# A change to a kernel

A Trainium2 kernel in raw Bass. Each change is traced through the code before it is run; then its result is given, and at the end why.

## The inputs

The reference program's inputs, by name, type and shape:

~~~text
x: float32 [2, 128, 256]
ctx_1024: float32 [2, 2048, 128]
mask_BxS2_bf1: bool [2, 2048]
L0_xattn_Wq: float32 [256, 2048]
L0_xattn_Wk: float32 [128, 1024]
L0_xattn_Wv: float32 [128, 1024]
L0_xattn_Wo: float32 [2048, 256]
L0_attn_in_proj_w: float32 [1288, 256]
L0_attn_conv_w: float32 [768, 1, 4]
L0_attn_conv_b: float32 [768]
L0_attn_A_log: float32 [8]
L0_attn_D: float32 [8]
L0_attn_dt_bias: float32 [8]
L0_attn_norm_w: float32 [512]
L0_attn_out_proj_w: float32 [256, 512]
L0_ffn_gate_w: float32 [16, 256]
L0_ffn_w1: float32 [16, 256, 176]
L0_ffn_w2: float32 [16, 176, 256]
L0_ffn_sw1: float32 [1, 256, 176]
L0_ffn_sw2: float32 [1, 176, 256]
~~~

## The kernel

This version passes the check below. Parts that the changes do not touch are left out, as marked.

~~~python
from contextlib import ExitStack
import concourse.bass as bass
from concourse import mybir
ALU = mybir.AluOpType
ACT = mybir.ActivationFunctionType
AX_X = mybir.AxisListType.X
F32 = mybir.dt.float32
F32R = mybir.dt.float32r
BF16 = mybir.dt.bfloat16
U8 = mybir.dt.uint8
P = 128
B = 2
D = 256
KT = D // P
S = 2048
ST = S // P
BANK = 512
NB = S // BANK
NKV = 8
SCALE = float(P) ** -0.5
MASKED = -1e30
DI = 512
NH = 8
HD = DI // NH
C = P // 2
NX = 6
NI = 2 * DI + 2 * P + NH
CW = 4
WARM_START, WARM_SSM, WARM_CONV, WARM_EXPERTS = 20, 32, 20, 24
E = 16
H = 176
NM = 24
G = 4
TPB = 4
LAG = 2
NPK = NM + LAG
PART = 32
W3 = 3 * PART
N_VEC = 2
EPS = 1e-5
def cross_attention_ssm_moe(nc, x, ctx, ctx_t, mask, wqk, wvo, win_t, small_by_row, small_by_head, wout_t, w_packs,
                            expert_rows, out):
    with ExitStack() as stack:
        def sem(name):
            return stack.enter_context(nc.semaphore(name))
        def psum(name, shape):
            return stack.enter_context(nc.psum_tensor(name, shape, F32))
        def sbuf_in(scope):
            return lambda name, shape, dt=F32: scope.enter_context(nc.sbuf_tensor(name, shape, dt))
        sc_ps = psum("sc_ps", [P, NB, BANK])
        tr_ps = psum("tr_ps", [P, 2, BANK])
        pv_ps = psum("pv_ps", [P, BANK])
        misc_ps = psum("misc_ps", [P, BANK])
        keep = sbuf_in(stack)
        x_sb = keep("x_sb", [P, B, D])
        ident = keep("ident", [P, P])
        after = keep("after", [P, P])
        after_in = keep("after_in", [P, P])
        upto = keep("upto", [P, P])
        upto_c = keep("upto_c", [P, C])
        win = keep("win", [P, KT, NI])
        by_row = keep("by_row", [P, NX * CW + NX + DI // P + KT * E])
        by_head = keep("by_head", [P, 3, NH])
        a_rate = keep("a_rate", [P, NH])
        any_valid = keep("any_valid", [P, B])
        stats = keep("stats", [P, B, 6])
# ... lines 67 to 114 left out
        l_sb = sbuf_in(late)
        x1 = l_sb("x1", [P, B, D])
        xn2 = l_sb("xn2", [P, B, D])
        x2T = l_sb("x2T", [P, KT, B * P])
        wout = l_sb("wout", [P, DI // P, D])
        conv = l_sb("conv", [P, NX, B, P])
        xc = l_sb("xc", [P, NX, B, P])
        dtv = l_sb("dtv", [P, 14, B, NH])
        dt = l_sb("dt", [P, B, NH])
        a_dt = l_sb("a_dt", [P, B, NH])
# ... lines 125 to 127 left out
        bc = l_sb("bc", [P, B, P])
        bc_in = l_sb("bc_in", [P, B, P])
        mT = l_sb("mT", [P, B, NH, P])
        xdt = l_sb("xdt", [P, B, NH, HD])
        xd = l_sb("xd", [P, B, NH, HD])
        xq = l_sb("xq", [P, B, 2, NH, HD])
        y_off = l_sb("y_off", [P, B, NH, HD])
        y_add = l_sb("y_add", [P, B, NH, HD])
        sz = l_sb("sz", [P, B, DI])
        y1 = l_sb("y1", [P, B, DI])
        y2 = l_sb("y2", [P, B, DI])
# ... lines 139 to 143 left out
        x2 = l_sb("x2", [P, B, D])
        xn3 = l_sb("xn3", [P, B, D])
# ... lines 146 to 152 left out
        pairs = l_sb("pairs", [P, B * G, 6])
        gsum = l_sb("gsum", [P, B, G])
        low_g = l_sb("low_g", [P, G, G])
        low_e = l_sb("low_e", [P, E, E])
        cmp_g = l_sb("cmp_g", [P, 3, B, G, G])
        rank_g = l_sb("rank_g", [P, B, G])
        sel_g = l_sb("sel_g", [P, B, G])
        cand = l_sb("cand", [P, B, E])
        cmp_e = l_sb("cmp_e", [P, 3, B, E, E])
        rank_e = l_sb("rank_e", [P, B, E])
        sel_e = l_sb("sel_e", [P, B, E])
        wsel = l_sb("wsel", [P, B, E])
        wsum = l_sb("wsum", [P, B])
# ... lines 166 to 176 left out
        hc_lo = l_sb("hc_lo", [P, 4, B * P], F32R)
        res = l_sb("res", [P, B, D])
        late.close()
        cut = [0, NX * CW, NX * CW + NX, NX * CW + NX + DI // P, NX * CW + NX + DI // P + KT * E]
        convw = by_row[:, cut[0]:cut[1]].rearrange("p (j w) -> p j w", w=CW)
        convb, normw = by_row[:, cut[1]:cut[2]], by_row[:, cut[2]:cut[3]]
        gate = by_row[:, cut[3]:cut[4]].rearrange("p (k e) -> p k e", e=E)
        alog, dskip, dtb = (by_head[:, k] for k in range(3))
        x_in, mask_in, vec_in, rows_in = sem("x_in"), sem("mask_in"), sem("vec_in"), sem("rows_in")
        ctxT_in = [sem(f"ctxT_in{b}") for b in range(B)]
        ctx_in = [sem(f"ctx_in{b}") for b in range(B)]
# ... lines 188 to 190 left out
        const_set, const_ok, split_hi, split_lo = sem("const_set"), sem("const_ok"), sem("split_hi"), sem("split_lo")
# ... lines 192 to 203 left out
        dt_ps, dt_abs, dt_exp, dt_one, dt_ln, a_ok = sem("dt_ps"), sem("dt_abs"), sem("dt_exp"), sem("dt_one"), sem("dt_ln"), sem("a_ok")
        xbc_ps, tap0, taps, xc_ok, z_ps, sz_ok = sem("xbc_ps"), sem("tap0"), sem("taps"), sem("xc_ok"), sem("z_ps"), sem("sz_ok")
        steps0_ok, steps1_ok, seg_ps, decay_ok = sem("steps0_ok"), sem("steps1_ok"), sem("seg_ps"), sem("decay_ok")
        ends_ps, ends_ok, xq_ok, off_ps = sem("ends_ps"), sem("ends_ok"), sem("xq_ok"), sem("off_ps")
        g_ps, bc_ok, bcin_ok, xh_ps, xdt_ok, mT_ok = sem("g_ps"), sem("bc_ok"), sem("bcin_ok"), sem("xh_ps"), sem("xdt_ok"), sem("mT_ok")
        ssm_ps, y2_ok, sq_ok, ss_ok, rinv_ok = sem("ssm_ps"), sem("y2_ok"), sem("sq_ok"), sem("ss_ok"), sem("rinv_ok")
        yT_ps, yT_ok, o_ps, x2_ok = sem("yT_ps"), sem("yT_ok"), sem("o_ps"), sem("x2_ok")
        dve_step = sem("dve_step")
        order_set, order_ok = sem("order_set"), sem("order_ok")
        gate_ps, sg_ok, comb_ok, combT_ps, combT_ok = sem("gate_ps"), sem("sg_ok"), sem("comb_ok"), sem("combT_ps"), sem("combT_ok")
        x3hi_ok, x3_ok, packhi_ok, pack_ok = sem("x3hi_ok"), sem("x3_ok"), sem("packhi_ok"), sem("pack_ok")
        h_ps, c_ps, h_act, hc_ok, hchi_ok, h_ok = sem("h_ps"), sem("c_ps"), sem("h_act"), sem("hc_ok"), sem("hchi_ok"), sem("h_ok")
# ... lines 216 to 243 left out
            def refill(r, k):
                sp.wait_ge(pack_ok, TPB * r + (k + 1 - TPB))
                sp.dma_start(packs[:, k], w_packs[TPB * r + k]).then_inc(packs_in[k], 16)
# ... lines 247 to 256 left out
        def _(pool):
# ... lines 258 to 268 left out
            def split_wqk(i):
                pool.wait_ge(wqk_in, 16 * i + 16)
                pool.wait_ge(qk_ps, i)
                pool.tensor_tensor(wqk_hi[:], wqk_sb[:], zero[:].broadcast_to(list(wqk_sb.shape)), ALU.add).then_inc(wqk_high, 1)
                pool.wait_ge(wqk_high, i + 1)
                pool.tensor_tensor(wqk_lo[:], wqk_sb[:], wqk_hi[:].bitcast(F32), ALU.subtract).then_inc(wqk_split, 1)
            def split_wvo(i, first):
                pool.wait_ge(wvo_in, 16 * i + 16)
                if not first:
                    pool.wait_ge(fold_ps, i)
                pool.tensor_tensor(wvo_hi[:], wvo_sb[:], zero[:].broadcast_to(list(wvo_sb.shape)), ALU.add).then_inc(wvo_high, 1)
                pool.wait_ge(wvo_high, i + 1)
                pool.tensor_tensor(wvo_lo[:], wvo_sb[:], wvo_hi[:].bitcast(F32), ALU.subtract).then_inc(wvo_split, 1)
# ... lines 282 to 303 left out
            def low_fold(i):
                pool.wait_ge(foldraw_ok, i)
                pool.tensor_tensor(fold_lo[:], fold_raw[:], fold_hi[:].bitcast(F32), ALU.subtract).then_inc(fold_ok, 1)
            def add_y(p, pp):
                pool.wait_ge(y_read, p + 2)
                for h in range(2):
                    pool.wait_ge(y_ok, 2 * p + h + 1)
                    pool.tensor_tensor(yacc[:, pp], yacc[:, pp], y_new[:, h], ALU.add).then_inc(y_ok, 1)
# ... lines 312 to 322 left out
            pool.wait_ge(var_ok, 2)
            pool.tensor_tensor(rstd[:], vare[:], mhalf[:], ALU.pow).then_inc(rstd_ok, 1)
            pool.memset(low_g[:], 1.0).then_inc(order_set, 1)
            pool.memset(low_e[:], 1.0).then_inc(order_set, 1)
            pool.memset(comb3[:], 0.0).then_inc(order_set, 1)
            pool.wait_ge(a_ok, 1)
            pool.tensor_tensor(steps[:, 1], a_dt[:, 1].unsqueeze(2).broadcast_to([P, NH, C]),
                               upto_c[:].unsqueeze(1).broadcast_to([P, NH, C]), ALU.mult).then_inc(steps1_ok, 1)
            pool.wait_ge(order_set, 3)
            pool.memset(comb3[:, :, E], 1.0).then_inc(order_ok, 1)
            pool.affine_select(out=low_g[:], in_=low_g[:], compare_op=ALU.is_gt, fill=0.0, base=0,
                               pattern=[[1, G], [-1, G]], channel_multiplier=0).then_inc(order_ok, 1)
            pool.affine_select(out=low_e[:], in_=low_e[:], compare_op=ALU.is_gt, fill=0.0, base=0,
                               pattern=[[1, E], [-1, E]], channel_multiplier=0).then_inc(order_ok, 1)
            pool.wait_ge(vec_in, 16 * N_VEC)
            pool.wait_ge(wout_in, 16)
            for j in range(DI // P):
                pool.tensor_scalar(wout[:, j], wout[:, j], normw[:, j:j + 1], 1.0, ALU.mult, ALU.mult).then_inc(wout_ok, 1)
            pool.wait_ge(ends_ok, 1)
            for b in range(B):
                pool.wait_ge(xdt_ok, b + 1)
                for c in range(2):
                    rows_c = slice(0, (c + 1) * C)
# ... lines 346 to 348 left out
            def low_pack(p, k):
                pool.wait_ge(packhi_ok, p + 1)
                pool.tensor_tensor(packs_lo[:, k], packs[:, k], packs_hi[:, k].bitcast(F32), ALU.subtract).then_inc(pack_ok, 1)
# ... lines 352 to 362 left out
        def pair_of(u):
            return u // 2
        @block.tensor
        def _(pe):
            def turn_tokens(src, done):
                for k in range(KT):
                    for b in range(B):
                        last = nc.tensor.transpose(tr_ps[:, 0, (k * B + b) * P:(k * B + b + 1) * P],
                                                   src[:, b, k * P:(k + 1) * P], ident[:])
                last.then_inc(done, 1)
            def split_products(dst, w_hi, w_lo, x_hi, x_lo, begins, ends):
                nc.tensor.matmul(dst, w_hi, x_hi, start=begins, stop=False)
                nc.tensor.matmul(dst, w_hi, x_lo, start=False, stop=False)
                return nc.tensor.matmul(dst, w_lo, x_hi, start=False, stop=ends)
            def project_q():
                for h in range(2):
                    for k in range(KT):
                        w, ts = slice(k * 2 * P + h * P, k * 2 * P + (h + 1) * P), slice(k * B * P, (k + 1) * B * P)
                        last = split_products(misc_ps[:, h * B * P:(h + 1) * B * P], wqk_hi[:, w], wqk_lo[:, w],
                                              xnT_hi[:, ts], xnT_lo[:, ts], k == 0, k == KT - 1)
                last.then_inc(q_ps, 1)
            def fold_k():
                split_products(misc_ps[:], wqk_hi[:, KT * 2 * P:], wqk_lo[:, KT * 2 * P:], qT_hi[:], qT_lo[:],
                               True, True).then_inc(qk_ps, 1)
            def fold_v():
                split_products(misc_ps[:], wvo_hi[:, 0:P], wvo_lo[:, 0:P], wvo_hi[:, P:], wvo_lo[:, P:],
                               True, True).then_inc(fold_ps, 1)
            def unit_scores(n, b, h, first):
                cols = slice(h * B * P + b * P, h * B * P + (b + 1) * P)
                for j in range(NB):
                    if not first:
                        pe.wait_ge(masked, 4 * n + (j - 3))
                    js = slice(j * BANK, (j + 1) * BANK)
                    nc.tensor.matmul(sc_ps[:, j], qk_hi[:, cols], ctxT_hi[b][:, js], start=True, stop=False)
                    nc.tensor.matmul(sc_ps[:, j], qk_hi[:, cols], ctxT_lo[b][:, js], start=False, stop=False)
                    nc.tensor.matmul(sc_ps[:, j], qk_lo[:, cols], ctxT_hi[b][:, js],
                                     start=False, stop=True).then_inc(scores, 1)
# ... lines 400 to 409 left out
            def pair_pv(pp, t):
                nc.tensor.matmul(pv_ps[:], ctx_hi[pp][:, t], pt[pp][:, t], start=(t == 0), stop=False)
                last = nc.tensor.matmul(pv_ps[:, 0:2 * P], ctx_lo[pp][:, t], pt[pp][:, t, 0:2 * P],
                                        start=False, stop=(t == ST - 1))
                if t == ST - 1:
                    last.then_inc(pv, 1)
            def pair_y():
                for h in range(2):
                    ts, ds = slice(h * P, (h + 1) * P), slice(h * D, (h + 1) * D)
                    last = split_products(misc_ps[:, ds], outT_hi[:, ts], outT_lo[:, ts], fold_hi[:, ds], fold_lo[:, ds],
                                          True, True)
                last.then_inc(y_ps, 1)
# ... lines 422 to 475 left out
            def keep_clock(bank, turns):
                for n in range(turns):
                    nc.tensor.transpose(bank[:, 0:P], ident[:], ident[:])
# ... lines 479 to 526 left out
                                                win[:, k, DI + j * P:DI + (j + 1) * P], x2T[:, k],
                                                start=(k == 0), stop=(k == KT - 1))
                last.then_inc(xbc_ps, 1)
            for b in range(B):
                for k in range(KT):
                    last = nc.tensor.matmul(sc_ps[:, 3] if b == 0 else pv_ps[:], x2T[:, k, b * P:(b + 1) * P],
                                            win[:, k, 0:DI], start=(k == 0), stop=(k == KT - 1))
                last.then_inc(z_ps, 1)
                if b == 0:
                    pe.wait_ge(const_ok, 8)
                    pe.wait_ge(a_ok, 1)
                    for k, tri in enumerate((after, after_in, upto)):
                        last = nc.tensor.matmul(tr_ps[:, 1, k * B * NH:(k + 1) * B * NH], tri[:],
                                                a_dt[:].rearrange("p b h -> p (b h)"), start=True, stop=True)
                    last.then_inc(ends_ps, 1)
                    pe.wait_ge(steps0_ok, 1)
                else:
                    pe.wait_ge(steps1_ok, 1)
                    pe.wait_ge(ends_ok, 1)
                nc.tensor.matmul(tr_ps[:, b], after_in[:], steps[:, b].rearrange("p h t -> p (h t)"),
                                 start=True, stop=True).then_inc(seg_ps, 1)
            pe.wait_ge(dt_abs, 1)
            keep_clock(misc_ps, WARM_CONV)
            pe.wait_ge(xc_ok, 1)
            for b in range(B):
                last = nc.tensor.matmul(misc_ps[:, b * P:(b + 1) * P], xc[:, 4, b], xc[:, 5, b], start=True, stop=True)
            last.then_inc(g_ps, 1)
            pe.wait_ge(xc_ok, 3)
            for b in range(B):
                for j in range(4):
                    last = nc.tensor.transpose(sc_ps[:, b, j * P:(j + 1) * P], xc[:, j, b], ident[:])
                last.then_inc(xh_ps, 1)
            for b in range(B):
                pe.wait_ge(bc_ok, 1)
                pe.wait_ge(sz_ok, b + 1)
                for c in range(2):
                    pe.wait_ge(xq_ok, 2 * b + c + 1)
                    rows_c = slice(0, (c + 1) * C)
                    last = nc.tensor.matmul((sc_ps[:, 3] if b == 0 else pv_ps[:])[c * C:(c + 1) * C],
                                            bc[rows_c, b, c * C:(c + 1) * C],
                                            xq[rows_c, b, c].rearrange("p h d -> p (h d)"), start=True, stop=True)
                last.then_inc(off_ps, 1)
                pe.wait_ge(mT_ok, b + 1)
                for h in range(NH):
                    last = nc.tensor.matmul((sc_ps[:, 2] if b == 0 else misc_ps[:])[:, h * HD:(h + 1) * HD], mT[:, b, h], xdt[:, b, h],
                                            start=True, stop=True)
                last.then_inc(ssm_ps, 1)
            for b in range(B):
                pe.wait_ge(y2_ok, b + 1)
                if b == 0:
# ... lines 577 to 579 left out
                last.then_inc(yT_ps, 1)
            pe.wait_ge(wout_ok, DI // P)
            for b in range(B):
                pe.wait_ge(yT_ok, b + 1)
# ... lines 584 to 596 left out
            def hidden(m, k):
                pe.wait_ge(pack_ok, m + 1)
                for kt in range(KT):
                    w = slice(kt * P, (kt + 1) * P)
                    last = split_products(sc_ps[:, k, 0:B * P], packs_hi[:, k, w], packs_lo[:, k, w],
                                          x3T_hi[:, kt], x3T_lo[:, kt], kt == 0, kt == KT - 1)
                last.then_inc(h_ps, 1)
# ... lines 604 to 613 left out
            def expert_out(m, k, begins, ends):
                pe.wait_ge(h_ok, m - 1)
                for b in range(B):
                    ts, ks = slice(b * P, (b + 1) * P), (k - LAG) % TPB
                    last = split_products((pv_ps if b == 0 else misc_ps)[:, 0:D], hc_hi[:, ks, ts], hc_lo[:, ks, ts],
                                          packs_hi[:, k, KT * P:], packs_lo[:, k, KT * P:], begins, ends)
                last.then_inc(h_used, 1)
            pe.wait_ge(x2_ok, B)
            pe.wait_ge(x3_ok, 1)
            for k in range(TPB):
                hidden(k, k)
            pe.wait_ge(comb_ok, 1)
            for b in range(B):
                last = nc.tensor.transpose(misc_ps[0:W3, b * P:(b + 1) * P], comb3[:, b], ident[:])
            last.then_inc(combT_ps, 1)
# ... lines 629 to 639 left out
        def _(act):
            def split_high(dst, src, arrived):
                act.wait_ge(arrived, 16)
                nc.scalar.copy(dst, src).then_inc(split_hi, 1)
# ... lines 644 to 679 left out
            def divide_y(p, pp):
                act.wait_ge(y_ps, p + 1)
                act.wait_ge(recips, p + 1)
                act.wait_ge(y_ok, 2 * p + 1)
                for h in range(2):
                    last = nc.scalar.activation(y_new[:, h], misc_ps[:, h * D:(h + 1) * D], ACT.Copy, scale=rz[:, pp, h:h + 1])
                last.then_inc(y_read, 1)
            def high_outT(p):
                act.wait_ge(pv_read, p + 1)
                nc.scalar.copy(outT_hi[:], outT[:]).then_inc(outThi_ok, 1)
            def high_parts(m, mu):
                for g in range(4):
                    act.wait_ge(turned, 4 * m + (g + 1))
                    nc.scalar.copy(pt[mu // 2][:, 4 * g:4 * g + 4, (mu % 2) * P:(mu % 2 + 1) * P],
                                   tr_ps[:, g % 2].rearrange("p (s t) -> p s t", s=4)).then_inc(turned_hi, 1)
            def exponentials(n, u):
                act.wait_ge(negmax, n + 1)
                nc.scalar.activation(probs[:, u % 2], probs[:, u % 2], ACT.Exp, bias=nmax[:, u % 2:u % 2 + 1], scale=1.0,
                                     accum_out=zsum[:, u:u + 1]).then_inc(exps, 1)
# ... lines 699 to 719 left out
            act.wait_ge(vec_in, 16 * N_VEC)
            nc.scalar.activation(a_rate[:], alog, ACT.Exp).then_inc(ahead_exp, 1)
            act.wait_ge(xnT_ps, 2)
            nc.scalar.copy(x2T[:].rearrange("p k t -> p (k t)"), tr_ps[:, 0]).then_inc(xnT_ok, 1)
            act.wait_ge(dt_abs, 1)
            nc.scalar.activation(dtv[:, 4], dtv[:, 3], ACT.Exp).then_inc(dt_exp, 1)
            def first_tap(order, c):
                act.wait_ge(xbc_ps, order + 1)
                for j in (2 * c, 2 * c + 1):
                    last = nc.scalar.activation(conv[:, j], sc_ps[:, c].rearrange("p (j b t) -> p j b t", j=2, b=B)[:, j % 2],
                                                ACT.Identity, bias=convb[:, j:j + 1], scale=convw[:, j, CW - 1:CW])
                last.then_inc(tap0, 1)
            first_tap(0, 2)
            act.wait_ge(dt_one, 1)
            nc.scalar.activation(dtv[:, 8], dtv[:, 5], ACT.Ln).then_inc(dt_ln, 1)
            first_tap(1, 0)
            first_tap(2, 1)
            act.wait_ge(ends_ps, 1)
            nc.scalar.activation(ends[:].rearrange("p k b h -> p (k b h)"), tr_ps[:, 1, 0:3 * B * NH], ACT.Exp).then_inc(ends_ok, 1)
            for b in range(B):
                act.wait_ge(seg_ps, b + 1)
                nc.scalar.activation(decay[:, b].rearrange("p h t -> p (h t)"), tr_ps[:, b], ACT.Exp).then_inc(decay_ok, 1)
            for order, c in enumerate((2, 0, 1)):
                act.wait_ge(taps, 6 * (order + 1))
                nc.scalar.activation(xc[:, 2 * c:2 * c + 2], conv[:, 2 * c:2 * c + 2], ACT.Silu).then_inc(xc_ok, 1)
            for b in range(B):
                act.wait_ge(z_ps, b + 1)
                nc.scalar.activation(sz[:, b], sc_ps[:, 3] if b == 0 else pv_ps[:], ACT.Silu).then_inc(sz_ok, 1)
            def high_pack(p, r, k):
                act.wait_ge(packs_in[k], 16 * r + 16)
                nc.scalar.copy(packs_hi[:, k], packs[:, k]).then_inc(packhi_ok, 1)
            for k in range(TPB):
                high_pack(k, 0, k)
            for b in range(B):
                act.wait_ge(y2_ok, b + 1)
                nc.scalar.activation(ysq[:, b], y2[:, b], ACT.Square, accum_out=ss[:, b:b + 1]).then_inc(sq_ok, 1)
                act.wait_ge(yT_ps, b + 1)
                nc.scalar.copy(yT[:, b].rearrange("p j t -> p (j t)"), tr_ps[:, b]).then_inc(yT_ok, 1)
            act.wait_ge(xnT_ps, 3)
            nc.scalar.copy(x3T[:].rearrange("p k t -> p (k t)"), tr_ps[:, 0]).then_inc(xnT_ok, 1)
            nc.scalar.copy(x3T_hi[:].rearrange("p k t -> p (k t)"), tr_ps[:, 0]).then_inc(x3hi_ok, 1)
            act.wait_ge(gate_ps, 1)
            nc.scalar.activation(sg[:].rearrange("p b e -> p (b e)"), pv_ps[:, 0:B * E], ACT.Sigmoid).then_inc(sg_ok, 1)
            def expert_act(m, k, first):
                act.wait_ge(h_ps, m + 1)
                if not first:
                    act.wait_ge(hc_ok, m - 3)
                nc.scalar.activation(hs[:, k], sc_ps[:, k, 0:B * P], ACT.Silu).then_inc(h_act, 1)
            for k in range(TPB):
                expert_act(k, k, True)
# ... lines 770 to 775 left out
            def expert_step(r, k, more):
                m = TPB * r + k
                expert_act(m, k, False)
                if more:
                    act.wait_ge(h_used, m - 2)
                    high_pack(m + 3, r if k == 0 else r + 1, (k + 3) % TPB)
# ... lines 782 to 787 left out
        def _(dve):
            def measure(src, b, turn):
                nc.vector.bn_stats(stats[:, b], src[:, b]).then_inc(bn_done, 1)
                dve.wait_ge(bn_done, B * (turn - 1) + b + 1)
                nc.vector.bn_aggr(mv[:, b], stats[:, b]).then_inc(mv_ok, 1)
            def normalise(dst, src, turn, first=0):
                for b in range(first, B):
                    measure(src, b, turn)
                dve.wait_ge(mv_ok, B * turn)
                nc.vector.tensor_scalar(vare[:], mv[:, :, 1], EPS, None, ALU.add).then_inc(var_ok, 1)
                dve.wait_ge(rstd_ok, turn)
                for b in range(B):
                    nc.vector.tensor_scalar(dst[:, b], src[:, b], mv[:, b, 0:1], rstd[:, b:b + 1],
                                            ALU.subtract, ALU.mult).then_inc(xn_ok, 1)
            def low_context(half):
                dve.wait_ge(split_T0, 1)
                cols = slice(half * S // 2, (half + 1) * S // 2)
                nc.vector.tensor_tensor(ctxT_lo[0][:, cols], ctxT_raw[0][:, cols], ctxT_hi[0][:, cols].bitcast(F32),
                                        ALU.subtract).then_inc(split_T0, 1)
            def penalties(b):
                nc.vector.tensor_scalar(pen[:, b], mask_u8[:, b], -1.0, -MASKED, ALU.add, ALU.mult).then_inc(pen_ok, 1)
                dve.wait_ge(pen_ok, b + 1)
            def valid(n, u):
                dve.wait_ge(negmax, n + 1)
                nc.vector.tensor_scalar(any_valid[:, u // 2:u // 2 + 1], nmax[:, u % 2:u % 2 + 1], -MASKED / 2, None,
                                        ALU.is_lt).then_inc(any_ok, 1)
            def take_outT(p):
                dve.wait_ge(pv, p + 1)
                nc.vector.tensor_reduce(outT[:], pv_ps[:].rearrange("p (z t) -> p t z", z=2), AX_X, ALU.add).then_inc(pv_read, 1)
            def take_y(p, pp):
                dve.wait_ge(y_ps, p + 1)
                dve.wait_ge(recips, p + 1)
                for h in range(2):
                    dve.wait_ge(y_ok, 2 * p + h + 1)
                    nc.vector.scalar_tensor_tensor(out=yacc[:, pp], in0=misc_ps[:, h * D:(h + 1) * D], scalar=rz[:, pp, h:h + 1],
                                                   in1=yacc[:, pp], op0=ALU.mult, op1=ALU.add).then_inc(y_ok, 1)
            def low_part(m, mu, g):
                dve.wait_ge(turned_hi, 4 * m + (g + 1))
                c = (mu % 2) * P
                t4 = slice(4 * g, 4 * g + 4)
                nc.vector.tensor_tensor(pt[mu // 2][:, t4, 2 * P + c:3 * P + c], tr_ps[:, g % 2].rearrange("p (s t) -> p s t", s=4),
                                        pt[mu // 2][:, t4, c:c + P].bitcast(F32), ALU.subtract).then_inc(turned_lo, 1)
            def low_copy(lo, src, hi, high, turn, done):
                dve.wait_ge(high, turn)
                nc.vector.tensor_tensor(lo[:], src, hi[:].bitcast(F32), ALU.subtract).then_inc(done, 1)
            def low_q(turn):
                low_copy(qk_lo, misc_ps[:], qk_hi, qkhi_ok, turn, qk_ok)
            def recip(p, pp, units):
                dve.wait_ge(exps, units)
                nc.vector.reciprocal(rz[:, pp], zsum[:, 2 * pp:2 * pp + 2]).then_inc(recips, 1)
# ... lines 838 to 892 left out
            def add_attention(b):
                dve.wait_ge(y_ok, 4 * NKV - 1 + 2 * b)
                nc.vector.scalar_tensor_tensor(out=x1[:, b], in0=yacc[:, b], scalar=any_valid[:, b:b + 1], in1=x_sb[:, b],
                                               op0=ALU.mult, op1=ALU.add).then_inc(x1_ok, 1)
                dve.wait_ge(x1_ok, b + 1)
# ... lines 898 to 906 left out
            def link(ins):
                done[0] += 1
                ins.then_inc(dve_step, 1)
                dve.wait_ge(dve_step, done[0])
# ... lines 911 to 918 left out
            nc.vector.tensor_tensor(nab, neg, pos, ALU.subtract).then_inc(dt_abs, 1)
            def other_taps(order, c):
                dve.wait_ge(tap0, order + 1)
                for n in range(6):
                    j, k = 2 * c + n % 2, n // 2 + 1
                    if n >= 2:
                        dve.wait_ge(taps, 6 * order + n - 1)
                    nc.vector.scalar_tensor_tensor(
                        out=conv[:, j, :, k:], in0=sc_ps[:, c].rearrange("p (j b t) -> p j b t", j=2, b=B)[:, j % 2, :, 0:P - k],
                        scalar=convw[:, j, CW - 1 - k:CW - k], in1=conv[:, j, :, k:], op0=ALU.mult, op1=ALU.add).then_inc(taps, 1)
            other_taps(0, 2)
            dve.wait_ge(dt_exp, 1)
            link(nc.vector.tensor_scalar(u1, e, 1.0, None, ALU.add))
            nc.vector.tensor_scalar(um, u1, -1.0, None, ALU.add).then_inc(dt_one, 1)
            dve.wait_ge(dt_one, 1)
            link(nc.vector.tensor_scalar(one, um, 0.0, None, ALU.is_equal))
# ... lines 935 to 942 left out
            nc.vector.scalar_tensor_tensor(out=a_dt[:], in0=dt[:], scalar=-1.0, in1=a_rate[:].unsqueeze(1).broadcast_to([P, B, NH]),
                                           op0=ALU.mult, op1=ALU.mult).then_inc(a_ok, 1)
            dve.wait_ge(a_ok, 1)
            dve.wait_ge(const_ok, 8)
            nc.vector.tensor_tensor(steps[:, 0], a_dt[:, 0].unsqueeze(2).broadcast_to([P, NH, C]),
                                    upto_c[:].unsqueeze(1).broadcast_to([P, NH, C]), ALU.mult).then_inc(steps0_ok, 1)
            other_taps(1, 0)
            other_taps(2, 1)
            dve.wait_ge(g_ps, 1)
            nc.vector.tensor_copy(bc[:].rearrange("p b t -> p (b t)"), misc_ps[:, 0:B * P]).then_inc(bc_ok, 1)
            dve.wait_ge(bc_ok, 1)
            nc.vector.tensor_tensor(bc_in[:], bc[:], upto[:].unsqueeze(1).broadcast_to([P, B, P]), ALU.mult).then_inc(bcin_ok, 1)
            for b in range(B):
                dve.wait_ge(xh_ps, b + 1)
                heads = sc_ps[:, b].rearrange("p (h d) -> p h d", h=NH)
                nc.vector.tensor_tensor(xdt[:, b], heads, dt[:, b].unsqueeze(2).broadcast_to([P, NH, HD]), ALU.mult).then_inc(xdt_ok, 1)
                link(nc.vector.tensor_tensor(xd[:, b], heads, dskip.unsqueeze(2).broadcast_to([P, NH, HD]), ALU.mult))
                dve.wait_ge(bcin_ok, 1)
                dve.wait_ge(decay_ok, b + 1)
                nc.vector.tensor_tensor(mT[:, b].rearrange("p h (c t) -> p h c t", c=2),
                                        decay[:, b].unsqueeze(2).broadcast_to([P, NH, 2, C]),
                                        bc_in[:, b].rearrange("p (c t) -> p c t", c=2).unsqueeze(1).broadcast_to([P, NH, 2, C]),
                                        ALU.mult).then_inc(mT_ok, 1)
            for b in range(B):
                dve.wait_ge(off_ps, b + 1)
                dve.wait_ge(ends_ok, 1)
                link(nc.vector.tensor_tensor(y_off[:, b], (sc_ps[:, 3] if b == 0 else pv_ps[:]).rearrange("p (h d) -> p h d", h=NH),
                                             ends[:, 2, b].unsqueeze(2).broadcast_to([P, NH, HD]), ALU.mult))
                link(nc.vector.tensor_tensor(y_add[:, b], y_off[:, b], xd[:, b], ALU.add))
                dve.wait_ge(ssm_ps, b + 1)
                link(nc.vector.tensor_tensor(y1[:, b], sc_ps[:, 2] if b == 0 else misc_ps[:], y_add[:, b].rearrange("p h d -> p (h d)"), ALU.add))
                dve.wait_ge(sz_ok, b + 1)
                nc.vector.tensor_tensor(y2[:, b], y1[:, b], sz[:, b], ALU.mult).then_inc(y2_ok, 1)
            dve.wait_ge(sq_ok, B)
            nc.vector.tensor_scalar(sse[:], ss[:], 1.0 / DI, EPS, ALU.mult, ALU.add).then_inc(ss_ok, 1)
            dve.wait_ge(rinv_ok, 1)
            for b in range(B):
                dve.wait_ge(o_ps, b + 1)
                nc.vector.scalar_tensor_tensor(out=x2[:, b], in0=sc_ps[:, b, 0:D], scalar=rinv[:, b:b + 1],
                                               in1=x1[:, b], op0=ALU.mult, op1=ALU.add).then_inc(x2_ok, 1)
            dve.wait_ge(x2_ok, B)
            normalise(xn3, x2, 3)
            dve.wait_ge(x3hi_ok, 1)
            nc.vector.tensor_tensor(x3T_lo[:].rearrange("p k t -> p (k t)"), tr_ps[:, 0],
                                    x3T_hi[:].rearrange("p k t -> p (k t)").bitcast(F32), ALU.subtract).then_inc(x3_ok, 1)
# ... lines 988 to 992 left out
            link(nc.vector.tensor_reduce(gsum[:].rearrange("p b g -> p (b g)"), pairs[:], AX_X, ALU.max))
            def two_best(val, n, low, cmp, rank, sel):
                mine = val[:].unsqueeze(3).broadcast_to([P, B, n, n])
                theirs = val[:].unsqueeze(2).broadcast_to([P, B, n, n])
                link(nc.vector.tensor_tensor(cmp[:, 0], theirs, mine, ALU.is_equal))
                for b in range(B):
                    last = nc.vector.tensor_tensor(cmp[:, 1, b], cmp[:, 0, b], low[:], ALU.mult)
                link(last)
                link(nc.vector.tensor_tensor(cmp[:, 2], theirs, mine, ALU.is_gt))
                link(nc.vector.tensor_tensor(cmp[:, 0], cmp[:, 2], cmp[:, 1], ALU.add))
                link(nc.vector.tensor_reduce(rank[:], cmp[:, 0], AX_X, ALU.add))
                link(nc.vector.tensor_scalar(sel[:], rank[:], 1.5, None, ALU.is_lt))
            dve.wait_ge(order_ok, 3)
            two_best(gsum, G, low_g, cmp_g, rank_g, sel_g)
            link(nc.vector.tensor_tensor(cand[:].rearrange("p b (g k) -> p (b g) k", k=E // G), sg4,
                                         sel_g[:].rearrange("p b g -> p (b g)").unsqueeze(2).broadcast_to([P, B * G, E // G]), ALU.mult))
            two_best(cand, E, low_e, cmp_e, rank_e, sel_e)
            link(nc.vector.tensor_tensor(wsel[:], cand[:], sel_e[:], ALU.mult))
            link(nc.vector.tensor_reduce(wsum[:], wsel[:], AX_X, ALU.add))
            link(nc.vector.tensor_scalar(wsum[:], wsum[:], 1e-20, None, ALU.add))
# ... lines 1013 to 1038 left out
def kernel(x, ctx_1024, mask_BxS2_bf1, L0_xattn_Wq, L0_xattn_Wk, L0_xattn_Wv, L0_xattn_Wo, L0_attn_in_proj_w,
# ... lines 1040 to 1044 left out
    def flat(a):
        return np.ascontiguousarray(np.asarray(a))
# ... lines 1047 to 1061 left out
            expert_rows[part * PART + e, e * H:(e + 1) * H] = 0x3F80
    small_by_row = np.concatenate([
        flat(L0_attn_conv_w).reshape(NX, P, CW).transpose(1, 0, 2).reshape(P, NX * CW), flat(L0_attn_conv_b).reshape(NX, P).T,
        flat(L0_attn_norm_w).reshape(DI // P, P).T, flat(L0_ffn_gate_w).T.reshape(KT, P, E).transpose(1, 0, 2).reshape(P, KT * E),
    ], axis=1)
    small_by_head = np.concatenate([flat(L0_attn_A_log), flat(L0_attn_D), flat(L0_attn_dt_bias)])
    arrays = {
        "x": flat(x), "ctx": ctx, "ctx_t": ctx.transpose(0, 2, 1), "mask": flat(mask_BxS2_bf1).view(np.uint8),
        "wqk": np.concatenate([wq, wk_t], axis=2), "wvo": np.concatenate([wv_t, wo], axis=2),
# ... lines 1071 to 1076 left out
    args = [nc.dram_tensor(name, a.shape, mybir.dt.from_np(a.dtype), kind="ExternalInput").ap() for name, a in arrays.items()]
    out = nc.dram_tensor("out", (B, P, D), F32, kind="ExternalOutput").ap()
# ... lines 1079 to 1081 left out
~~~

## The check

Each version is built for the chip and then run in the instruction-level simulator with its race detector on. The run must end, and the outputs must be finite and agree with the reference within bounds. A version can fail by a data race, a semaphore race, a deadlock, NaN or inf, wrong values, a read of memory that it has not written, or a refusal by the build. The simulator fills memory that was never written with NaN and refuses most reads of bytes that still belong to an earlier tile.

## Change 1, to the kernel above

~~~diff
--- before.py
+++ after.py
@@ -26,7 +26,7 @@
 NX = 6
 NI = 2 * DI + 2 * P + NH
 CW = 4
-WARM_START, WARM_SSM, WARM_CONV, WARM_EXPERTS = 20, 32, 20, 24
+WARM_START, WARM_SSM, WARM_CONV, WARM_EXPERTS, WARM_GATE = 20, 32, 10, 24, 24
 E = 16
 H = 176
 NM = 24
@@ -59,8 +59,8 @@
         upto = keep("upto", [P, P])
         upto_c = keep("upto_c", [P, C])
         win = keep("win", [P, KT, NI])
-        by_row = keep("by_row", [P, NX * CW + NX + DI // P + KT * E])
-        by_head = keep("by_head", [P, 3, NH])
+        by_row = keep("by_row", [P, NX * CW + NX + 2 * (DI // P) + KT * E + E])
+        by_head = keep("by_head", [P, 2, NH])
         a_rate = keep("a_rate", [P, NH])
         any_valid = keep("any_valid", [P, B])
         stats = keep("stats", [P, B, 6])
@@ -129,10 +129,9 @@
         bc_in = l_sb("bc_in", [P, B, P])
         mT = l_sb("mT", [P, B, NH, P])
         xdt = l_sb("xdt", [P, B, NH, HD])
-        xd = l_sb("xd", [P, B, NH, HD])
+        skip = l_sb("skip", [P, DI // P, P])
         xq = l_sb("xq", [P, B, 2, NH, HD])
         y_off = l_sb("y_off", [P, B, NH, HD])
-        y_add = l_sb("y_add", [P, B, NH, HD])
         sz = l_sb("sz", [P, B, DI])
         y1 = l_sb("y1", [P, B, DI])
         y2 = l_sb("y2", [P, B, DI])
@@ -153,13 +152,16 @@
         pairs = l_sb("pairs", [P, B * G, 6])
         gsum = l_sb("gsum", [P, B, G])
         low_g = l_sb("low_g", [P, G, G])
-        low_e = l_sb("low_e", [P, E, E])
         cmp_g = l_sb("cmp_g", [P, 3, B, G, G])
         rank_g = l_sb("rank_g", [P, B, G])
         sel_g = l_sb("sel_g", [P, B, G])
         cand = l_sb("cand", [P, B, E])
-        cmp_e = l_sb("cmp_e", [P, 3, B, E, E])
-        rank_e = l_sb("rank_e", [P, B, E])
+        best = l_sb("best", [P, 2, B])
+        ties = l_sb("ties", [P, 2, B, E])
+        placed = l_sb("placed", [P, 2, B, E])
+        place = l_sb("place", [P, 2, B])
+        picked = l_sb("picked", [P, 2, B, E])
+        others = l_sb("others", [P, B, E])
         sel_e = l_sb("sel_e", [P, B, E])
         wsel = l_sb("wsel", [P, B, E])
         wsum = l_sb("wsum", [P, B])
@@ -177,11 +179,14 @@
         hc_lo = l_sb("hc_lo", [P, 4, B * P], F32R)
         res = l_sb("res", [P, B, D])
         late.close()
-        cut = [0, NX * CW, NX * CW + NX, NX * CW + NX + DI // P, NX * CW + NX + DI // P + KT * E]
+        cut = [0]
+        for width in (NX * CW, NX, DI // P, DI // P, KT * E, E):
+            cut.append(cut[-1] + width)
         convw = by_row[:, cut[0]:cut[1]].rearrange("p (j w) -> p j w", w=CW)
         convb, normw = by_row[:, cut[1]:cut[2]], by_row[:, cut[2]:cut[3]]
-        gate = by_row[:, cut[3]:cut[4]].rearrange("p (k e) -> p k e", e=E)
-        alog, dskip, dtb = (by_head[:, k] for k in range(3))
+        dskip, places = by_row[:, cut[3]:cut[4]], by_row[:, cut[5]:cut[6]]
+        gate = by_row[:, cut[4]:cut[5]].rearrange("p (k e) -> p k e", e=E)
+        alog, dtb = (by_head[:, k] for k in range(2))
         x_in, mask_in, vec_in, rows_in = sem("x_in"), sem("mask_in"), sem("vec_in"), sem("rows_in")
         ctxT_in = [sem(f"ctxT_in{b}") for b in range(B)]
         ctx_in = [sem(f"ctx_in{b}") for b in range(B)]
@@ -209,6 +214,7 @@
         ssm_ps, y2_ok, sq_ok, ss_ok, rinv_ok = sem("ssm_ps"), sem("y2_ok"), sem("sq_ok"), sem("ss_ok"), sem("rinv_ok")
         yT_ps, yT_ok, o_ps, x2_ok = sem("yT_ps"), sem("yT_ok"), sem("o_ps"), sem("x2_ok")
         dve_step = sem("dve_step")
+        skip_ok = sem("skip_ok")
         order_set, order_ok = sem("order_set"), sem("order_ok")
         gate_ps, sg_ok, comb_ok, combT_ps, combT_ok = sem("gate_ps"), sem("sg_ok"), sem("comb_ok"), sem("combT_ps"), sem("combT_ok")
         x3hi_ok, x3_ok, packhi_ok, pack_ok = sem("x3hi_ok"), sem("x3_ok"), sem("packhi_ok"), sem("pack_ok")
@@ -323,17 +329,16 @@
             pool.wait_ge(var_ok, 2)
             pool.tensor_tensor(rstd[:], vare[:], mhalf[:], ALU.pow).then_inc(rstd_ok, 1)
             pool.memset(low_g[:], 1.0).then_inc(order_set, 1)
-            pool.memset(low_e[:], 1.0).then_inc(order_set, 1)
             pool.memset(comb3[:], 0.0).then_inc(order_set, 1)
             pool.wait_ge(a_ok, 1)
             pool.tensor_tensor(steps[:, 1], a_dt[:, 1].unsqueeze(2).broadcast_to([P, NH, C]),
                                upto_c[:].unsqueeze(1).broadcast_to([P, NH, C]), ALU.mult).then_inc(steps1_ok, 1)
-            pool.wait_ge(order_set, 3)
+            pool.wait_ge(order_set, 2)
             pool.memset(comb3[:, :, E], 1.0).then_inc(order_ok, 1)
             pool.affine_select(out=low_g[:], in_=low_g[:], compare_op=ALU.is_gt, fill=0.0, base=0,
                                pattern=[[1, G], [-1, G]], channel_multiplier=0).then_inc(order_ok, 1)
-            pool.affine_select(out=low_e[:], in_=low_e[:], compare_op=ALU.is_gt, fill=0.0, base=0,
-                               pattern=[[1, E], [-1, E]], channel_multiplier=0).then_inc(order_ok, 1)
+            for j in range(DI // P):
+                pool.tensor_scalar(skip[:, j], ident[:], dskip[:, j:j + 1], 1.0, ALU.mult, ALU.mult).then_inc(skip_ok, 1)
             pool.wait_ge(vec_in, 16 * N_VEC)
             pool.wait_ge(wout_in, 16)
             for j in range(DI // P):
@@ -527,24 +532,25 @@
                                                 win[:, k, DI + j * P:DI + (j + 1) * P], x2T[:, k],
                                                 start=(k == 0), stop=(k == KT - 1))
                 last.then_inc(xbc_ps, 1)
-            for b in range(B):
-                for k in range(KT):
-                    last = nc.tensor.matmul(sc_ps[:, 3] if b == 0 else pv_ps[:], x2T[:, k, b * P:(b + 1) * P],
-                                            win[:, k, 0:DI], start=(k == 0), stop=(k == KT - 1))
-                last.then_inc(z_ps, 1)
+            pe.wait_ge(const_ok, 8)
+            pe.wait_ge(a_ok, 1)
+            for k, tri in enumerate((after, after_in, upto)):
+                last = nc.tensor.matmul(tr_ps[:, 1, k * B * NH:(k + 1) * B * NH], tri[:],
+                                        a_dt[:].rearrange("p b h -> p (b h)"), start=True, stop=True)
+            last.then_inc(ends_ps, 1)
+            for b in range(B):
                 if b == 0:
-                    pe.wait_ge(const_ok, 8)
-                    pe.wait_ge(a_ok, 1)
-                    for k, tri in enumerate((after, after_in, upto)):
-                        last = nc.tensor.matmul(tr_ps[:, 1, k * B * NH:(k + 1) * B * NH], tri[:],
-                                                a_dt[:].rearrange("p b h -> p (b h)"), start=True, stop=True)
-                    last.then_inc(ends_ps, 1)
                     pe.wait_ge(steps0_ok, 1)
                 else:
                     pe.wait_ge(steps1_ok, 1)
                     pe.wait_ge(ends_ok, 1)
                 nc.tensor.matmul(tr_ps[:, b], after_in[:], steps[:, b].rearrange("p h t -> p (h t)"),
                                  start=True, stop=True).then_inc(seg_ps, 1)
+            for b in range(B):
+                for k in range(KT):
+                    last = nc.tensor.matmul(sc_ps[:, 3] if b == 0 else pv_ps[:], x2T[:, k, b * P:(b + 1) * P],
+                                            win[:, k, 0:DI], start=(k == 0), stop=(k == KT - 1))
+                last.then_inc(z_ps, 1)
             pe.wait_ge(dt_abs, 1)
             keep_clock(misc_ps, WARM_CONV)
             pe.wait_ge(xc_ok, 1)
@@ -556,7 +562,16 @@
                 for j in range(4):
                     last = nc.tensor.transpose(sc_ps[:, b, j * P:(j + 1) * P], xc[:, j, b], ident[:])
                 last.then_inc(xh_ps, 1)
-            for b in range(B):
+            pe.wait_ge(skip_ok, DI // P)
+            for b in range(B):
+                pe.wait_ge(mT_ok, b + 1)
+                y_ps_b = sc_ps[:, 2] if b == 0 else misc_ps[:]
+                for j in range(DI // P):
+                    nc.tensor.matmul(y_ps_b[:, j * P:(j + 1) * P], xc[:, j, b], skip[:, j], start=True, stop=False)
+                    for h in (2 * j, 2 * j + 1):
+                        last = nc.tensor.matmul(y_ps_b[:, h * HD:(h + 1) * HD], mT[:, b, h], xdt[:, b, h],
+                                                start=False, stop=(h % 2 == 1))
+                last.then_inc(ssm_ps, 1)
                 pe.wait_ge(bc_ok, 1)
                 pe.wait_ge(sz_ok, b + 1)
                 for c in range(2):
@@ -566,11 +581,6 @@
                                             bc[rows_c, b, c * C:(c + 1) * C],
                                             xq[rows_c, b, c].rearrange("p h d -> p (h d)"), start=True, stop=True)
                 last.then_inc(off_ps, 1)
-                pe.wait_ge(mT_ok, b + 1)
-                for h in range(NH):
-                    last = nc.tensor.matmul((sc_ps[:, 2] if b == 0 else misc_ps[:])[:, h * HD:(h + 1) * HD], mT[:, b, h], xdt[:, b, h],
-                                            start=True, stop=True)
-                last.then_inc(ssm_ps, 1)
             for b in range(B):
                 pe.wait_ge(y2_ok, b + 1)
                 if b == 0:
@@ -622,6 +632,7 @@
             pe.wait_ge(x3_ok, 1)
             for k in range(TPB):
                 hidden(k, k)
+            keep_clock(misc_ps, WARM_GATE)
             pe.wait_ge(comb_ok, 1)
             for b in range(B):
                 last = nc.tensor.transpose(misc_ps[0:W3, b * P:(b + 1) * P], comb3[:, b], ident[:])
@@ -729,9 +740,9 @@
                     last = nc.scalar.activation(conv[:, j], sc_ps[:, c].rearrange("p (j b t) -> p j b t", j=2, b=B)[:, j % 2],
                                                 ACT.Identity, bias=convb[:, j:j + 1], scale=convw[:, j, CW - 1:CW])
                 last.then_inc(tap0, 1)
-            first_tap(0, 2)
             act.wait_ge(dt_one, 1)
             nc.scalar.activation(dtv[:, 8], dtv[:, 5], ACT.Ln).then_inc(dt_ln, 1)
+            first_tap(0, 2)
             first_tap(1, 0)
             first_tap(2, 1)
             act.wait_ge(ends_ps, 1)
@@ -739,9 +750,12 @@
             for b in range(B):
                 act.wait_ge(seg_ps, b + 1)
                 nc.scalar.activation(decay[:, b].rearrange("p h t -> p (h t)"), tr_ps[:, b], ACT.Exp).then_inc(decay_ok, 1)
+            nc.scalar.preload_act_table_set("silu_and_others")
             for order, c in enumerate((2, 0, 1)):
                 act.wait_ge(taps, 6 * (order + 1))
                 nc.scalar.activation(xc[:, 2 * c:2 * c + 2], conv[:, 2 * c:2 * c + 2], ACT.Silu).then_inc(xc_ok, 1)
+            act.wait_ge(bcin_ok, 1)
+            nc.scalar.copy(bc[:].rearrange("p b t -> p (b t)"), misc_ps[:, 0:B * P]).then_inc(bc_ok, 1)
             for b in range(B):
                 act.wait_ge(z_ps, b + 1)
                 nc.scalar.activation(sz[:, b], sc_ps[:, 3] if b == 0 else pv_ps[:], ACT.Silu).then_inc(sz_ok, 1)
@@ -755,6 +769,7 @@
                 nc.scalar.activation(ysq[:, b], y2[:, b], ACT.Square, accum_out=ss[:, b:b + 1]).then_inc(sq_ok, 1)
                 act.wait_ge(yT_ps, b + 1)
                 nc.scalar.copy(yT[:, b].rearrange("p j t -> p (j t)"), tr_ps[:, b]).then_inc(yT_ok, 1)
+            nc.scalar.preload_act_table_set("sigmoid_and_others")
             act.wait_ge(xnT_ps, 3)
             nc.scalar.copy(x3T[:].rearrange("p k t -> p (k t)"), tr_ps[:, 0]).then_inc(xnT_ok, 1)
             nc.scalar.copy(x3T_hi[:].rearrange("p k t -> p (k t)"), tr_ps[:, 0]).then_inc(x3hi_ok, 1)
@@ -926,7 +941,6 @@
                     nc.vector.scalar_tensor_tensor(
                         out=conv[:, j, :, k:], in0=sc_ps[:, c].rearrange("p (j b t) -> p j b t", j=2, b=B)[:, j % 2, :, 0:P - k],
                         scalar=convw[:, j, CW - 1 - k:CW - k], in1=conv[:, j, :, k:], op0=ALU.mult, op1=ALU.add).then_inc(taps, 1)
-            other_taps(0, 2)
             dve.wait_ge(dt_exp, 1)
             link(nc.vector.tensor_scalar(u1, e, 1.0, None, ALU.add))
             nc.vector.tensor_scalar(um, u1, -1.0, None, ALU.add).then_inc(dt_one, 1)
@@ -946,31 +960,34 @@
             dve.wait_ge(const_ok, 8)
             nc.vector.tensor_tensor(steps[:, 0], a_dt[:, 0].unsqueeze(2).broadcast_to([P, NH, C]),
                                     upto_c[:].unsqueeze(1).broadcast_to([P, NH, C]), ALU.mult).then_inc(steps0_ok, 1)
+            other_taps(0, 2)
             other_taps(1, 0)
             other_taps(2, 1)
             dve.wait_ge(g_ps, 1)
-            nc.vector.tensor_copy(bc[:].rearrange("p b t -> p (b t)"), misc_ps[:, 0:B * P]).then_inc(bc_ok, 1)
-            dve.wait_ge(bc_ok, 1)
-            nc.vector.tensor_tensor(bc_in[:], bc[:], upto[:].unsqueeze(1).broadcast_to([P, B, P]), ALU.mult).then_inc(bcin_ok, 1)
-            for b in range(B):
+            nc.vector.tensor_tensor(bc_in[:], misc_ps[:, 0:B * P].rearrange("p (b t) -> p b t", b=B),
+                                    upto[:].unsqueeze(1).broadcast_to([P, B, P]), ALU.mult).then_inc(bcin_ok, 1)
+            def x_dt(b):
                 dve.wait_ge(xh_ps, b + 1)
-                heads = sc_ps[:, b].rearrange("p (h d) -> p h d", h=NH)
-                nc.vector.tensor_tensor(xdt[:, b], heads, dt[:, b].unsqueeze(2).broadcast_to([P, NH, HD]), ALU.mult).then_inc(xdt_ok, 1)
-                link(nc.vector.tensor_tensor(xd[:, b], heads, dskip.unsqueeze(2).broadcast_to([P, NH, HD]), ALU.mult))
+                nc.vector.tensor_tensor(xdt[:, b], sc_ps[:, b].rearrange("p (h d) -> p h d", h=NH),
+                                        dt[:, b].unsqueeze(2).broadcast_to([P, NH, HD]), ALU.mult).then_inc(xdt_ok, 1)
+            def decayed(b):
                 dve.wait_ge(bcin_ok, 1)
                 dve.wait_ge(decay_ok, b + 1)
                 nc.vector.tensor_tensor(mT[:, b].rearrange("p h (c t) -> p h c t", c=2),
                                         decay[:, b].unsqueeze(2).broadcast_to([P, NH, 2, C]),
                                         bc_in[:, b].rearrange("p (c t) -> p c t", c=2).unsqueeze(1).broadcast_to([P, NH, 2, C]),
                                         ALU.mult).then_inc(mT_ok, 1)
+            x_dt(0)
+            x_dt(1)
+            decayed(0)
+            decayed(1)
+            dve.wait_ge(ends_ok, 1)
             for b in range(B):
                 dve.wait_ge(off_ps, b + 1)
-                dve.wait_ge(ends_ok, 1)
                 link(nc.vector.tensor_tensor(y_off[:, b], (sc_ps[:, 3] if b == 0 else pv_ps[:]).rearrange("p (h d) -> p h d", h=NH),
                                              ends[:, 2, b].unsqueeze(2).broadcast_to([P, NH, HD]), ALU.mult))
-                link(nc.vector.tensor_tensor(y_add[:, b], y_off[:, b], xd[:, b], ALU.add))
                 dve.wait_ge(ssm_ps, b + 1)
-                link(nc.vector.tensor_tensor(y1[:, b], sc_ps[:, 2] if b == 0 else misc_ps[:], y_add[:, b].rearrange("p h d -> p (h d)"), ALU.add))
+                link(nc.vector.tensor_tensor(y1[:, b], sc_ps[:, 2] if b == 0 else misc_ps[:], y_off[:, b].rearrange("p h d -> p (h d)"), ALU.add))
                 dve.wait_ge(sz_ok, b + 1)
                 nc.vector.tensor_tensor(y2[:, b], y1[:, b], sz[:, b], ALU.mult).then_inc(y2_ok, 1)
             dve.wait_ge(sq_ok, B)
@@ -980,8 +997,10 @@
                 dve.wait_ge(o_ps, b + 1)
                 nc.vector.scalar_tensor_tensor(out=x2[:, b], in0=sc_ps[:, b, 0:D], scalar=rinv[:, b:b + 1],
                                                in1=x1[:, b], op0=ALU.mult, op1=ALU.add).then_inc(x2_ok, 1)
-            dve.wait_ge(x2_ok, B)
-            normalise(xn3, x2, 3)
+                dve.wait_ge(x2_ok, b + 1)
+                if b == 0:
+                    measure(x2, 0, 3)
+            normalise(xn3, x2, 3, 1)
             dve.wait_ge(x3hi_ok, 1)
             nc.vector.tensor_tensor(x3T_lo[:].rearrange("p k t -> p (k t)"), tr_ps[:, 0],
                                     x3T_hi[:].rearrange("p k t -> p (k t)").bitcast(F32), ALU.subtract).then_inc(x3_ok, 1)
@@ -1002,11 +1021,22 @@
                 link(nc.vector.tensor_tensor(cmp[:, 0], cmp[:, 2], cmp[:, 1], ALU.add))
                 link(nc.vector.tensor_reduce(rank[:], cmp[:, 0], AX_X, ALU.add))
                 link(nc.vector.tensor_scalar(sel[:], rank[:], 1.5, None, ALU.is_lt))
-            dve.wait_ge(order_ok, 3)
+            dve.wait_ge(order_ok, 2)
             two_best(gsum, G, low_g, cmp_g, rank_g, sel_g)
             link(nc.vector.tensor_tensor(cand[:].rearrange("p b (g k) -> p (b g) k", k=E // G), sg4,
                                          sel_g[:].rearrange("p b g -> p (b g)").unsqueeze(2).broadcast_to([P, B * G, E // G]), ALU.mult))
-            two_best(cand, E, low_e, cmp_e, rank_e, sel_e)
+            for turn in range(2):
+                now = (cand if turn == 0 else others)[:]
+                link(nc.vector.tensor_reduce(best[:, turn], now, AX_X, ALU.max))
+                link(nc.vector.tensor_tensor(ties[:, turn], now, best[:, turn].unsqueeze(2).broadcast_to([P, B, E]), ALU.is_equal))
+                link(nc.vector.tensor_tensor(placed[:, turn], ties[:, turn], places.unsqueeze(1).broadcast_to([P, B, E]), ALU.mult))
+                link(nc.vector.tensor_reduce(place[:, turn], placed[:, turn], AX_X, ALU.max))
+                link(nc.vector.tensor_tensor(picked[:, turn], placed[:, turn],
+                                             place[:, turn].unsqueeze(2).broadcast_to([P, B, E]), ALU.is_equal))
+                if turn == 0:
+                    link(nc.vector.scalar_tensor_tensor(out=others[:], in0=picked[:, 0], scalar=-4.0, in1=cand[:],
+                                                        op0=ALU.mult, op1=ALU.add))
+            link(nc.vector.tensor_tensor(sel_e[:], picked[:, 0], picked[:, 1], ALU.add))
             link(nc.vector.tensor_tensor(wsel[:], cand[:], sel_e[:], ALU.mult))
             link(nc.vector.tensor_reduce(wsum[:], wsel[:], AX_X, ALU.add))
             link(nc.vector.tensor_scalar(wsum[:], wsum[:], 1e-20, None, ALU.add))
@@ -1062,9 +1092,10 @@
             expert_rows[part * PART + e, e * H:(e + 1) * H] = 0x3F80
     small_by_row = np.concatenate([
         flat(L0_attn_conv_w).reshape(NX, P, CW).transpose(1, 0, 2).reshape(P, NX * CW), flat(L0_attn_conv_b).reshape(NX, P).T,
-        flat(L0_attn_norm_w).reshape(DI // P, P).T, flat(L0_ffn_gate_w).T.reshape(KT, P, E).transpose(1, 0, 2).reshape(P, KT * E),
+        flat(L0_attn_norm_w).reshape(DI // P, P).T, np.repeat(flat(L0_attn_D), HD).reshape(DI // P, P).T, flat(L0_ffn_gate_w).T.reshape(KT, P, E).transpose(1, 0, 2).reshape(P, KT * E),
+        np.broadcast_to(np.arange(E, 0, -1, dtype=np.float32), (P, E)),
     ], axis=1)
-    small_by_head = np.concatenate([flat(L0_attn_A_log), flat(L0_attn_D), flat(L0_attn_dt_bias)])
+    small_by_head = np.concatenate([flat(L0_attn_A_log), flat(L0_attn_dt_bias)])
     arrays = {
         "x": flat(x), "ctx": ctx, "ctx_t": ctx.transpose(0, 2, 1), "mask": flat(mask_BxS2_bf1).view(np.uint8),
         "wqk": np.concatenate([wq, wk_t], axis=2), "wvo": np.concatenate([wv_t, wo], axis=2),
~~~

### Trace

1. Hunks in order.
   - `WARM_CONV` 20→10, new `WARM_GATE`.
   - `by_row` gains 4+16 columns; `by_head` loses one row.
   - `xd`, `y_add`, `low_e`, `cmp_e`, `rank_e` go. `skip`, `best`, `ties`, `placed`, `place`, `picked`, `others` come.
   - `cut` is rebuilt; `dskip` and `places` now come from `by_row`.
   - New semaphore `skip_ok`. Pool drops `low_e` (order_set 3→2, order_ok 3→2) and writes `skip`.
   - PE puts the ends and seg matmuls before z. The ssm group now starts with a skip matmul and precedes off. `keep_clock(misc_ps, WARM_GATE)` is added.
   - ACT: Ln comes before `first_tap(0, 2)`, two table preloads are added, and ACT copies `bc`.
   - DVE: `other_taps(0, 2)` moves later, `bc_in` reads PSUM, xdt/mT are reordered, x2 is measured early, and expert selection is new.
   - Host arrays change.

2. Parameter layout. The widths 24, 6, 4, 4, 32, 16 give cut = 0, 24, 30, 34, 38, 70, 86. `by_row` has 24+6+8+32+16 = 86 columns, and the host concatenation uses the same order. `dskip` is `np.repeat(D, 64)` as (4,128).T, so column j, row p holds D of channel 128j+p. `places` is 16..1 on every row. `by_head` keeps alog and dtb in both places. The DMA lines that fill them are left out.

3. Space. `xd` and `y_add` gave 4096 bytes each, `low_e` 1024, `cmp_e` 6144. `skip` takes 2048 and the selection tiles a few hundred. Late memory shrinks. Later `l_sb` addresses move down, and their relation to early buffers and prefetches sits in left-out lines. Of the printed late writes, Pool's memsets follow `var_ok` 2, after the attention result is in x1.

4. Does Pool read `dskip` before its DMA lands? The skip loop stands before `pool.wait_ge(vec_in, 16 * N_VEC)`. Pool has, however, passed `pool.wait_ge(a_ok, 1)`. ACT waits `vec_in` at 32 before its dt Exp, whose `dt_exp` DVE awaits before it reaches a_dt and `a_ok`. The chain vec_in → dt_exp → a_ok orders the read. `ident` was already used by PE to make x2T, on which dt depends, so its writing precedes `a_ok` too. Operand forms match the `wout` scaling: SBUF only, fp32 scalar.

5. Order counts. `order_set` now receives low_g and comb3 = 2, and the wait is 2. `order_ok` receives the comb3 column and the low_g select = 2, and DVE waits 2. Both agree, and no increment of either remains beyond those.

6. Could the early section deadlock? PE issues xbc, then waits `a_ok`.
   - ACT: Exp (dt_exp 1), waits `dt_one`.
   - DVE: waits dt_exp, makes `um` (dt_one 1).
   - ACT: Ln (dt_ln), then first_tap with xbc_ps 1..3, already supplied.
   - DVE: a_ok 1, steps0_ok 1, then `other_taps(0, 2)` on tap0 1.
   - PE: ends_ps, seg for b=0; Pool gives steps1_ok after a_ok; ACT gives ends_ok; PE seg for b=1, then z.

   The `taps` waits run 1..4 for order 0, 7..10 for order 1 and 13..16 for order 2, matching 6 increments each; ACT awaits 6, 12, 18. No cycle appears.

7. Banks there. Ends writes tr_ps bank 1 columns 0..47. Seg b=1 overwrites that bank only after `ends_ok`. Seg b=0 uses bank 0, whose x2T copy ACT finished before Exp. Z writes sc_ps bank 3 and pv_ps, while taps read banks 0 to 2. No shared bank.

8. `bc` and `bc_in`. DVE waits `g_ps` and reads misc_ps columns 0..255, one PSUM input with `upto` from SBUF. ACT's copy waits `bcin_ok`, so the two engines never read that bank together. Does PE overwrite misc_ps before ACT is done? The b=0 ssm goes to sc_ps bank 2. Then PE waits `bc_ok` 1 before off(0), and b=1 is the first to write misc_ps. That wait settles it. DVE no longer reads `bc`.

9. Is `xdt` complete when ssm reads it? The old `xq_ok` wait now comes later; PE waits only `mT_ok` b+1. DVE issues xdt(0), xdt(1), mT(0), mT(1). The Trainium skill states that the VectorE queue is strict FIFO, and that a next op normally starts only once the pipe empties. Here another engine reads after a later op's completion. For b=1, xdt(1) is followed by mT(0) and mT(1). For b=0, it is followed by xdt(1) and mT(0). `link(last)` after two writes in `two_best` relies on the same completion order, and its result is read back. This closes.

10. Accumulation in the ssm bank. For j=0 the skip matmul starts and clears the bank's bits, then writes columns 0..127; heads 0 and 1 add into 0..63 and 64..127 without start. j=1 clears bits again, but group 0 is already finished and its data stays, as the Trainium skill's PSUM page says. For j=3, heads 6 and 7 add into 384..511. Value: xc[:, j, b] transposed times diag(D) is x·D per token and channel, what `xd` supplied. xc has `xc_ok` 3, skip has `skip_ok` 4. Bank 2's tap reads ended before mT(0).

11. Off section. Off(0) waits sz_ok 1 and xq_ok 1, 2. Pool gives those after ends_ok and xdt_ok. DVE awaits off_ps then ssm_ps, both of which PE issues without needing y2. y1 = ssm + y_off includes the skip term once. ACT reaches sz after bcin_ok, which needs only the first silu. No cycle.

12. Early measure. x2_ok 1 is awaited before `measure(x2, 0, 3)`. bn_done then awaits 5; `normalise(..., 1)` handles b=1 with wait 6, after `x2_ok` 2, and mv_ok waits 6. Turn 2 reads of mv precede on the same queue, and DVE has since waited on later increments of its own, those of `link`.

13. Selection. best = max; ties times places; place = the largest, hence the lowest index; picked is one element, since nonmatching entries are 0 and place ≥ 1. others = cand − 4·picked falls below zero, so turn 1 finds the second. sel_e is their sum. Every op is linked. Shapes are [P,B,E] and [P,B]. Ranking gave the same two with the same tie rule.

14. `keep_clock(misc_ps, WARM_GATE)`: the last printed reader, y1 of b=1, precedes y2_ok 2, which PE awaited. combT and expert_out overwrite columns 0..127 later in PE order. The gate result is in pv_ps. Lines 584 to 596 are left out.

15. Table preloads touch no tensor. The Trainium skill names `sigmoid_and_others` but not `silu_and_others`; whether the builder accepts the call is not shown. Loads are inserted where needed, so values should not hinge on them.

16. Weighing: no printed line shows a fault. The riskiest new access is Pool's read of `dskip` ahead of its own vec_in wait, closed by `pool.wait_ge(a_ok, 1)` through ACT's wait. Next is the misc_ps overwrite, closed by `pe.wait_ge(bc_ok, 1)`. What remains is the unseen address layout and the preload call. The forecast is a pass.

Verdict before the run: it passes the check (chance of passing: 84 in 100).

### Result

The version passed the check.

## Why change 1 passed

A near version failed with a data race:

~~~text
PsumBankConflict: PSUM bank conflict (core 0): Activation READ(misc_ps) and the earlier DVE READ(misc_ps) both use PSUM bank 7, partitions 0-31, and nothing orders them: the earlier instruction is DVE instruction #673 and engine Activation is only synchronized with DVE instructions through #672.
Prior Instruction I-2551 : DVE TensorTensor wait:S[g_ps]>=1 out=[dt.float32@bc_in_set:[[256, 128], [1, 256]]] in=[dt.float32@misc_ps_set:[[512, 128], [1, 256]], dt.float32@upto_set:[[128, 128], [0, 2], [1, 128]]] op=AluOpType.mult  update:S[bcin_ok]++1
[cut]
~~~

From that version to this one:

~~~diff
--- before.py
+++ after.py
@@ -569,7 +569,7 @@
                 for j in range(DI // P):
                     nc.tensor.matmul(y_ps_b[:, j * P:(j + 1) * P], xc[:, j, b], skip[:, j], start=True, stop=False)
-                for h in range(NH):
-                    last = nc.tensor.matmul(y_ps_b[:, h * HD:(h + 1) * HD], mT[:, b, h], xdt[:, b, h],
-                                            start=False, stop=True)
+                    for h in (2 * j, 2 * j + 1):
+                        last = nc.tensor.matmul(y_ps_b[:, h * HD:(h + 1) * HD], mT[:, b, h], xdt[:, b, h],
+                                                start=False, stop=(h % 2 == 1))
                 last.then_inc(ssm_ps, 1)
                 pe.wait_ge(bc_ok, 1)
@@ -755,5 +755,5 @@
                 act.wait_ge(taps, 6 * (order + 1))
                 nc.scalar.activation(xc[:, 2 * c:2 * c + 2], conv[:, 2 * c:2 * c + 2], ACT.Silu).then_inc(xc_ok, 1)
-            act.wait_ge(g_ps, 1)
+            act.wait_ge(bcin_ok, 1)
             nc.scalar.copy(bc[:].rearrange("p b t -> p (b t)"), misc_ps[:, 0:B * P]).then_inc(bc_ok, 1)
             for b in range(B):
~~~

The narrowest place is `misc_ps` columns 0..255, which DVE reads for `bc_in` and ACT copies to `bc`. In the near version ACT waited on `g_ps`, the same PE increment that released DVE. The message says DVE instruction #673 and ACT's read "both use PSUM bank 7, partitions 0-31, and nothing orders them". It prints that DVE read as the TensorTensor that updates `bcin_ok`. The passing line `act.wait_ge(bcin_ok, 1)` makes ACT wait for that very instruction.

The rule comes from the message and the Trainium skill's PSUM page: two different engines on one bank and quadrant must be ordered, reads against reads included. PE's next write to `misc_ps`, for b=1, is held by `pe.wait_ge(bc_ok, 1)`, which stands in the b=0 trip.

The new accumulation in bank 2 of `sc_ps` also holds. Each `start=True` skip matmul clears the whole bank's bits, by the PSUM page. Because heads 2j and 2j+1 follow at once, they add into columns whose bits are still set, and later clears leave the finished data alone.

On a chip. No chip run of this version is shown, and a pass in the simulator leaves that open.

The trace in hindsight. The forecast was right. Step 8 decides it: it names `bcin_ok` as what keeps DVE and ACT from reading the bank together, and `bc_ok` as what holds PE back. Step 10 closes the accumulation with the right whole-bank rule.

Step 11 is false where it says `bcin_ok` "needs only the first silu". DVE reaches that instruction after `other_taps(2, 1)`, so all three `tap0` increments and 18 `taps` are needed too. None waits on ACT's copy, so the absence of a cycle stands.

The pass settles that the build takes both `preload_act_table_set` calls, left open in step 15, and that the smaller late layout of step 3 runs clean in the simulator. Steps 3, 14 and 15 rested partly on left-out lines or unseen builder behaviour.

To carry over. When a PSUM copy moves to another engine while the first engine still reads that bank, check that the second waits on an increment that covers the first engine's read, not only on the producer's semaphore that both share.
